# Ordering of the shared edge-mask buffer at the first block boundary, and completion counting for the stores back to the resident state

A Trainium2 kernel in raw Bass, reviewed for correctness before it was run.

## The reference

~~~python
import numpy as np
import jax
import jax.numpy as jnp
def _softmax(x, axis=-1):
    return jax.nn.softmax(x, axis=axis)
def _gelu(x):
    return jax.nn.gelu(x, approximate=True)
def _silu(x):
    return jax.nn.silu(x)
def _sigmoid(x):
    return jax.nn.sigmoid(x)
def _layernorm(x, axis=-1, eps=1e-05):
    m = jnp.mean(x, axis=axis, keepdims=True)
    v = jnp.var(x, axis=axis, keepdims=True)
    return (x - m) / jnp.sqrt(v + eps)
def _scatter_add(tgt, idx, src, axis=0):
    return tgt.at[idx].add(src)
def _segment_sum(src, seg, n):
    return jax.ops.segment_sum(src, seg, n)
kernel_name = 'mk_adj_resnorm_d4_adj_r2_41ba8f'
def setup_inputs(seed: int=0):
    np.random.seed(seed)
    _w = jnp.asarray
    def _rec_inputs():
        import jax
        import jax.numpy as jnp
        _gk = jax.random.key(seed)
        x = 7.22e-05 + 1 * jax.random.normal(jax.random.fold_in(_gk, 1), (32, 256, 256), jnp.float32)
        _w = (1.0 + jnp.arange(256, dtype=jnp.float32)) ** (-0.5)
        _w = _w / _w.mean()
        _pij = jnp.clip(0.015625 * _w[:, None] * _w[None, :], 0.0, 1.0)
        _a = jax.random.uniform(jax.random.fold_in(_gk, 2), (32, 256, 256)) < _pij
        adj = _a.astype(jnp.int32)
        return (x, adj)
    x, adj = _rec_inputs()
    def _L0_gnn_setup():
        import jax, jax.numpy as jnp
        import numpy as np
        NEG_INF = -1000000000.0
        ALPHA = 0.1
        key = jax.random.key(seed)
        k1, k2, k3, k4, k5 = jax.random.split(key, 5)
        B, N, Din, Dout = (8, 1024, 256, 256)
        features = jax.random.normal(k1, (B, N, Din), dtype=jnp.float32)
        graph = jax.random.randint(k2, (B, N, N), 0, 2, dtype=jnp.int64)
        lim_w = 1.414 * np.sqrt(6.0 / (Din + Dout))
        w = jax.random.uniform(k3, (Din, Dout), jnp.float32, -lim_w, lim_w)
        lim_a = 1.414 * np.sqrt(6.0 / (Dout + 1))
        a1 = jax.random.uniform(k4, (Dout, 1), jnp.float32, -lim_a, lim_a)
        a2 = jax.random.uniform(k5, (Dout, 1), jnp.float32, -lim_a, lim_a)
        return {'features': features, 'graph': graph, 'w': w, 'a1': a1, 'a2': a2}
    _L0_gnn_all = _L0_gnn_setup()
    _L0_gnn_in = {k: v for k, v in _L0_gnn_all.items() if k in ('w', 'a1', 'a2')}
    del _L0_gnn_all
    def _L1_gnn_setup():
        import jax, jax.numpy as jnp
        import numpy as np
        L = 3
        D = 256
        B, N = (8, 512)
        EPS = 1e-05
        def layernorm(x, gamma, beta):
            mu = jnp.mean(x, axis=-1, keepdims=True)
            var = jnp.var(x, axis=-1, keepdims=True)
            return (x - mu) * jax.lax.rsqrt(var + EPS) * gamma + beta
        key = jax.random.key(seed)
        ks = jax.random.split(key, 12)
        s = 1.0 / np.sqrt(D)
        node_features = jax.random.normal(ks[0], (B, N, D), dtype=jnp.float32)
        adjacency_matrix = jax.random.randint(ks[1], (B, N, N), 0, 2, dtype=jnp.int32)
        return {'node_features': node_features, 'adjacency_matrix': adjacency_matrix, 'attn_w': jax.random.normal(ks[2], (L, 2 * D), dtype=jnp.float32) * (1.0 / np.sqrt(2 * D)), 'attn_b': jax.random.normal(ks[3], (L,), dtype=jnp.float32) * 0.01, 'W1': jax.random.normal(ks[4], (L, D, 4 * D), dtype=jnp.float32) * s, 'b1': jnp.zeros((L, 4 * D), dtype=jnp.float32), 'W2': jax.random.normal(ks[5], (L, 4 * D, D), dtype=jnp.float32) * (1.0 / np.sqrt(4 * D)), 'b2': jnp.zeros((L, D), dtype=jnp.float32), 'g1': jnp.ones((L, D), dtype=jnp.float32), 'beta1': jnp.zeros((L, D), dtype=jnp.float32), 'g2': jnp.ones((L, D), dtype=jnp.float32), 'beta2': jnp.zeros((L, D), dtype=jnp.float32)}
    _L1_gnn_all = _L1_gnn_setup()
    _L1_gnn_in = {k: v for k, v in _L1_gnn_all.items() if k in ('attn_w', 'attn_b', 'W1', 'b1', 'W2', 'b2', 'g1', 'beta1', 'g2', 'beta2')}
    del _L1_gnn_all
    def _L2_gnn_setup():
        import jax, jax.numpy as jnp
        import numpy as np
        NEG_SLOPE = 0.2
        key = jax.random.key(seed)
        k1, k2, k3, k4, k5 = jax.random.split(key, 5)
        B, N, H = (8, 512, 256)
        node_features = jax.random.normal(k1, (B, N, H), dtype=jnp.float32)
        adjacency_matrix = jax.random.randint(k2, (B, N, N), 0, 2, dtype=jnp.int32)
        scale = 1.0 / np.sqrt(2 * H)
        attn_w_src = jax.random.uniform(k3, (H,), jnp.float32, -scale, scale)
        attn_w_dst = jax.random.uniform(k4, (H,), jnp.float32, -scale, scale)
        attn_b = jax.random.uniform(k5, (1,), jnp.float32, -scale, scale)
        return {'node_features': node_features, 'adjacency_matrix': adjacency_matrix, 'attn_w_src': attn_w_src, 'attn_w_dst': attn_w_dst, 'attn_b': attn_b}
    _L2_gnn_all = _L2_gnn_setup()
    _L2_gnn_in = {k: v for k, v in _L2_gnn_all.items() if k in ('attn_w_src', 'attn_w_dst', 'attn_b')}
    del _L2_gnn_all
    def _L3_gnn_setup():
        import jax, jax.numpy as jnp
        import numpy as np
        ALPHA = 0.2
        K_NUM = 16
        NEG_INF = -9000000000000000.0
        key = jax.random.key(seed)
        k1, k2, k3, k4 = jax.random.split(key, 4)
        B, N, F_in, F_out = (4, 1024, 256, 256)
        h = jax.random.normal(k1, (B, N, F_in), dtype=jnp.float32)
        adj = jax.random.randint(k2, (B, N, N), 0, 2, dtype=jnp.int32)
        def xavier(k, shape, gain=1.414):
            fan_in, fan_out = (shape[0], shape[1])
            bound = gain * np.sqrt(6.0 / (fan_in + fan_out))
            return jax.random.uniform(k, shape, jnp.float32, -bound, bound)
        W = xavier(k3, (F_in, F_out))
        a = xavier(k4, (2 * F_out, 1))
        return {'h': h, 'adj': adj, 'W': W, 'a': a}
    _L3_gnn_all = _L3_gnn_setup()
    _L3_gnn_in = {k: v for k, v in _L3_gnn_all.items() if k in ('W', 'a')}
    del _L3_gnn_all
    return {'x': x, 'adj': adj, 'L0_gnn_w': _L0_gnn_in['w'], 'L0_gnn_a1': _L0_gnn_in['a1'], 'L0_gnn_a2': _L0_gnn_in['a2'], 'L1_gnn_attn_w': _L1_gnn_in['attn_w'], 'L1_gnn_attn_b': _L1_gnn_in['attn_b'], 'L1_gnn_W1': _L1_gnn_in['W1'], 'L1_gnn_b1': _L1_gnn_in['b1'], 'L1_gnn_W2': _L1_gnn_in['W2'], 'L1_gnn_b2': _L1_gnn_in['b2'], 'L1_gnn_g1': _L1_gnn_in['g1'], 'L1_gnn_beta1': _L1_gnn_in['beta1'], 'L1_gnn_g2': _L1_gnn_in['g2'], 'L1_gnn_beta2': _L1_gnn_in['beta2'], 'L2_gnn_attn_w_src': _L2_gnn_in['attn_w_src'], 'L2_gnn_attn_w_dst': _L2_gnn_in['attn_w_dst'], 'L2_gnn_attn_b': _L2_gnn_in['attn_b'], 'L3_gnn_W': _L3_gnn_in['W'], 'L3_gnn_a': _L3_gnn_in['a']}
def reference(x, adj, L0_gnn_w, L0_gnn_a1, L0_gnn_a2, L1_gnn_attn_w, L1_gnn_attn_b, L1_gnn_W1, L1_gnn_b1, L1_gnn_W2, L1_gnn_b2, L1_gnn_g1, L1_gnn_beta1, L1_gnn_g2, L1_gnn_beta2, L2_gnn_attn_w_src, L2_gnn_attn_w_dst, L2_gnn_attn_b, L3_gnn_W, L3_gnn_a):
    import jax
    import jax.numpy as jnp
    def _L0_gnn_ref(features, graph, w, a1, a2):
        import jax, jax.numpy as jnp
        import numpy as np
        NEG_INF = -1000000000.0
        ALPHA = 0.1
        hidden = jnp.einsum('bni,io->bno', features, w)
        s1 = hidden @ a1
        s2 = hidden @ a2
        e = jax.nn.leaky_relu(s1 + jnp.swapaxes(s2, 1, 2), negative_slope=ALPHA)
        e = jnp.where(graph == 0, NEG_INF, e)
        attn = jax.nn.softmax(e, axis=-1)
        h_prime = jnp.einsum('bij,bjo->bio', attn, hidden)
        return jax.nn.elu(h_prime)
    def _L1_gnn_ref(node_features, adjacency_matrix, attn_w, attn_b, W1, b1, W2, b2, g1, beta1, g2, beta2):
        import jax, jax.numpy as jnp
        import numpy as np
        L = 3
        D = 256
        B, N = (8, 512)
        EPS = 1e-05
        def layernorm(x, gamma, beta):
            mu = jnp.mean(x, axis=-1, keepdims=True)
            var = jnp.var(x, axis=-1, keepdims=True)
            return (x - mu) * jax.lax.rsqrt(var + EPS) * gamma + beta
        n = adjacency_matrix.shape[-1]
        mask = adjacency_matrix.astype(jnp.float32) + jnp.eye(n, dtype=jnp.float32) > 0
        x = node_features
        d = x.shape[-1]
        for l in range(attn_w.shape[0]):
            si = x @ attn_w[l, :d]
            sj = x @ attn_w[l, d:]
            scores = si[:, :, None] + sj[:, None, :] + attn_b[l]
            scores = jnp.where(scores >= 0, scores, 0.2 * scores)
            scores = jnp.where(mask, scores, -jnp.inf)
            attn = jax.nn.softmax(scores, axis=-1)
            agg = jnp.einsum('bij,bjd->bid', attn, x)
            h = layernorm(x + agg, g1[l], beta1[l])
            ff = jax.nn.gelu(h @ W1[l] + b1[l], approximate=False) @ W2[l] + b2[l]
            x = layernorm(h + ff, g2[l], beta2[l])
        return x
    def _L2_gnn_ref(node_features, adjacency_matrix, attn_w_src, attn_w_dst, attn_b):
        import jax, jax.numpy as jnp
        import numpy as np
        NEG_SLOPE = 0.2
        B, N, H = node_features.shape
        s_src = jnp.einsum('bnh,h->bn', node_features, attn_w_src)
        s_dst = jnp.einsum('bnh,h->bn', node_features, attn_w_dst)
        scores = s_src[:, :, None] + s_dst[:, None, :] + attn_b[0]
        scores = jax.nn.leaky_relu(scores, negative_slope=NEG_SLOPE)
        adj = adjacency_matrix.astype(jnp.float32) + jnp.eye(N, dtype=jnp.float32)[None]
        scores = jnp.where(adj == 0, -jnp.inf, scores)
        attn = jax.nn.softmax(scores, axis=-1)
        return jnp.einsum('bij,bjh->bih', attn, node_features)
    def _L3_gnn_ref(h, adj, W, a):
        import jax, jax.numpy as jnp
        import numpy as np
        ALPHA = 0.2
        K_NUM = 16
        NEG_INF = -9000000000000000.0
        F_out = W.shape[1]
        Wh = jnp.einsum('bnf,fo->bno', h, W)
        a1, a2 = (a[:F_out, 0], a[F_out:, 0])
        e_src = Wh @ a1
        e_dst = Wh @ a2
        e = e_src[:, :, None] + e_dst[:, None, :]
        e = jnp.where(e > 0, e, ALPHA * e)
        e = jnp.where(adj > 0, e, NEG_INF)
        attention = jax.nn.softmax(e, axis=2)
        topk_vals = jax.lax.top_k(attention, K_NUM)[0]
        kth = topk_vals[:, :, -1:]
        attention = jnp.where(attention < kth, 0.0, attention)
        h_prime = jnp.einsum('bij,bjo->bio', attention, Wh)
        return jax.nn.elu(h_prime)
    x = _layernorm(x + _L0_gnn_ref(x, adj, L0_gnn_w, L0_gnn_a1, L0_gnn_a2), axis=-1)
    x = _layernorm(x + _L1_gnn_ref(x, adj, L1_gnn_attn_w, L1_gnn_attn_b, L1_gnn_W1, L1_gnn_b1, L1_gnn_W2, L1_gnn_b2, L1_gnn_g1, L1_gnn_beta1, L1_gnn_g2, L1_gnn_beta2), axis=-1)
    x = _layernorm(x + _L2_gnn_ref(x, adj, L2_gnn_attn_w_src, L2_gnn_attn_w_dst, L2_gnn_attn_b), axis=-1)
    x = _layernorm(x + _L3_gnn_ref(x, adj, L3_gnn_W, L3_gnn_a), axis=-1)
    return x
_drawn_inputs = setup_inputs
def setup_inputs(seed=0):
    import zlib
    import numpy as np
    out = dict(_drawn_inputs(seed))
    spreads = {'L1_gnn_b1': (0.0, 0.1),
     'L1_gnn_b2': (0.0, 0.1),
     'L1_gnn_g1': (1.0, 0.2),
     'L1_gnn_beta1': (0.0, 0.1),
     'L1_gnn_g2': (1.0, 0.2),
     'L1_gnn_beta2': (0.0, 0.1)}
    factors = {'L1_gnn_attn_b': 64.0, 'L2_gnn_attn_w_src': 3.017}
    for name, (base, spread) in spreads.items():
        noise = np.random.default_rng([zlib.crc32(name.encode()), seed]).standard_normal(out[name].shape)
        drawn = base * np.exp(spread * noise) if base else spread * noise
        out[name] = jnp.asarray(drawn.astype(out[name].dtype))
    for name, factor in factors.items():
        out[name] = (out[name] * factor).astype(out[name].dtype)
    return out
~~~

## The kernel before

This version failed with a data race:

~~~text
RaceCondition: Single-core race (core 0)
READ(adj_mask) without proper synchronization with prior op WRITE(adj_mask) that updates mask_in to 16, but this READ only waited on mask_in >= 0. The prior op is SDMA packets on HWDGE queue of SP (qSPDynamicHW) engines 0,1,2,3,4,5,6,7,8,9,10,11,12,13,14,15 (#140 on engine 0).
Prior Instruction I-255 :  SP DMACopy out=[dt.int8@adj_mask_set:[[1024, 128], [1, 1024]]] in=[dt.int8@edges_set:[[16384, 128], [1, 1024]]] queue=qSPDynamicHW mode=Copy oob_is_err=True cce_op=AluOpType.bypass single_packet=False ant_dge_precooked=False  update:S[mask_in]+=16
Current Instruction I-1006 :  PL TensorScalarAffineSelect out=[dt.int8@loop_mask_set:[[1024, 128], [1, 1024]]] in=[R[Pool_zero], dt.int8@adj_mask_set:[[1024, 128], [1, 1024]]] base=0 pattern=[[0, 2], [128, 2], [-1, 256]] channel_multiplier=1 compare_op=AluOpType.not_equal fill_value=nan  update:S[loops_made]++1
~~~

Parts that the change does not touch are left out, as marked.

~~~python
import concourse.bass as bass
from concourse import mybir
from contextlib import ExitStack
F32 = mybir.dt.float32
F32R = mybir.dt.float32r
I32 = mybir.dt.int32
I8 = mybir.dt.int8
ALU = mybir.AluOpType
ACT = mybir.ActivationFunctionType
P = 128
GRAPHS, N, D = 32, 256, 256
PAIRS = GRAPHS // 2
T = 2 * N // P
KT = D // P
TOK = 2 * N
LAYERS, FF = 3, 1024
FT = FF // P
BLOCKS = 6
UNITS = BLOCKS * PAIRS
FFN = (1, 2, 3)
PROJ = (0, 5)
TOPK = 5
ALPHA = (0.1, 0.2, 0.2, 0.2, 0.2, 0.2)
EPS = 1e-5
BIG = 2.0 ** 64
FFN0 = FFN[0] * PAIRS
LAST = UNITS - PAIRS
V_ATT, V_B1, V_G1, V_BETA1, V_SRC, V_DST, V_ROWS = 0, 12, 36, 42, 48, 50, 52
def graph_stack(nc, x, adj, w0, a0_src, a0_dst, attn_w, attn_b, w1, b1, w2, b2, g1, beta1, g2, beta2,
# ... lines 30 to 33 left out
    x_outer = nc.dram_tensor("x_outer", (P, PAIRS * T, D), F32, kind="Internal").ap()
    w_split = nc.dram_tensor("w_split", (LAYERS, 4, P, KT * FF), F32, kind="Internal").ap()
    ctx = ExitStack()
    with ctx:
        def sb(name, shape, dt=F32):
            return ctx.enter_context(nc.sbuf_tensor(name, shape, dt))
        def sem(name):
            return ctx.enter_context(nc.semaphore(name))
        state = sb("state", [P, PAIRS * T, D])
        edges = sb("edges", [P, PAIRS * T, N], I8)
        w1_hi = sb("w1_hi", [P, KT, FF], F32R)
# ... lines 45 to 71 left out
        act_hi = sb("act_hi", [P, 4, TOK], F32R)
        act_lo = sb("act_lo", [P, 4, TOK], F32R)
        y2 = sb("y2", [P, T, D])
        s_col = sb("s_col", [P, T])
        row_max = sb("row_max", [P, T])
        z_max = sb("z_max", [P, T])
        m_col = sb("m_col", [P, T])
        exp_bias = sb("exp_bias", [P, 2, T])
        row_sum = sb("row_sum", [P, T])
        inv_sum = sb("inv_sum", [P, T])
        top_a = sb("top_a", [P, T, 8])
        top_b = sb("top_b", [P, T, 8])
        stats = [sb(f"stats{i}", [P, T, 6]) for i in range(3)]
        mean_var = [sb(f"mean_var{i}", [P, T, 2]) for i in range(3)]
        var_eps = [sb(f"var_eps{i}", [P, T]) for i in range(3)]
        rstd = [sb(f"rstd{i}", [P, T]) for i in range(3)]
        adj_in = act[:, :, :].bitcast(I32).rearrange("p a (t j) -> p (a t) j", j=N)
        hT = attn[:, :, :].rearrange("p (u a) n -> p u (a n)", u=KT)
        x_saved = values
        neg = y2
        pos = h_res
        bank = [ctx.enter_context(nc.psum_tensor(f"bank{i}", [P, 512], F32)) for i in range(8)]
        TR = bank[0:2]
        ACC = bank[2:4]
        HID = bank[4:8]
        MIXB, S_BANK, D_BANK = HID[0:2], HID[2], HID[3]
        consts_in = sem("consts_in")
        wproj_in = sem("wproj_in")
        chunk_in = [sem(f"chunk_in{i}") for i in range(2)]
        chunk_split = sem("chunk_split")
        chunk_part = sem("chunk_part")
        split_saved = sem("split_saved")
        w1_in = sem("w1_in")
        w2_in = sem("w2_in")
        ident_ready = sem("ident_ready")
        vec_mm = sem("vec_mm")
        vec_ready = sem("vec_ready")
        wa_ready = sem("wa_ready")
        prep_ready = sem("prep_ready")
        bb_ready = sem("bb_ready")
        xs_in = sem("xs_in")
        xm_in = sem("xm_in")
        mask_in = sem("mask_in")
        adj_loaded = sem("adj_loaded")
        mask_made = sem("mask_made")
        loops_made = sem("loops_made")
        edges_saved = sem("edges_saved")
        state_saved = sem("state_saved")
        outer_saved = sem("outer_saved")
        saved_in = sem("saved_in")
        out_saved = sem("out_saved")
        x_turned = sem("x_turned")
        xT_ready = sem("xT_ready")
        scored = sem("scored")
        projected = sem("projected")
        values_ready = sem("values_ready")
        s_ready = sem("s_ready")
        max_ready = sem("max_ready")
        z_ready = sem("z_ready")
        m_ready = sem("m_ready")
        bias_ready = sem("bias_ready")
        exps_done = sem("exps_done")
        weights_made = sem("weights_made")
        inv_ready = sem("inv_ready")
        top_step = sem("top_step")
        attn_ready = sem("attn_ready")
        attn_turned = sem("attn_turned")
        attnT_a = sem("attnT_a")
        attnT_d = sem("attnT_d")
        mixed = sem("mixed")
        elu_parts = sem("elu_parts")
        elu_exp = sem("elu_exp")
        elu_sum = sem("elu_sum")
        y_ready = sem("y_ready")
        stats_done = [sem(f"stats_done{i}") for i in range(3)]
        moments = [sem(f"moments{i}") for i in range(3)]
        var_ready = [sem(f"var_ready{i}") for i in range(3)]
        rstd_ready = [sem(f"rstd_ready{i}") for i in range(3)]
        normed = [sem(f"normed{i}") for i in range(3)]
        n_turned = sem("n_turned")
        hT_ready = sem("hT_ready")
        h_hi_ready = sem("h_hi_ready")
        h_ready = sem("h_ready")
        res_scaled = sem("res_scaled")
        res_ready = sem("res_ready")
        hid_done = sem("hid_done")
        act_ready = sem("act_ready")
        act_hi_ready = sem("act_hi_ready")
        act_split = sem("act_split")
        ff_done = sem("ff_done")
        y2_ready = sem("y2_ready")
        x_scaled = sem("x_scaled")
        x_ready = sem("x_ready")
        outer_added = sem("outer_added")
        taken = sem("taken")
        block = ctx.enter_context(nc.Block())
        def rows(pair):
            return bass.ds(pair * T, T)
        def words(w):
# ... lines 171 to 183 left out
        def drive(eng, step):
            def of(g):
                return int(g // PAIRS) if 0 <= g < UNITS else None
            def straight(k):
                step(k, of(k - 1), of(k), of(k + 1), of(k + 2))
# ... lines 189 to 194 left out
                with eng.Fori(first, PAIRS - 3) as p:
                    step(p + b * PAIRS, b, b, b, b)
                for p in range(PAIRS - 3, PAIRS):
                    straight(b * PAIRS + p)
        def known(g, least=1):
            return not isinstance(g, int) or g >= least
        @block.sync
        def _(sp):
            ld = nc.allow_non_contiguous_dma(reason="small constants")
            ld.__enter__()
            sp.dma_start(x_front[:, :, :], x_t[:, 0:T, :]).then_inc(xs_in, 16)
            for base, src in ((V_ATT, attn_w.rearrange("l (r q) -> (l r) q", q=P)),
                              (V_B1, b1.rearrange("l (r q) -> (l r) q", q=P)),
                              (V_G1, g1.rearrange("l (r q) -> (l r) q", q=P)),
                              (V_BETA1, beta1.rearrange("l (r q) -> (l r) q", q=P)),
                              (V_SRC, l2_src.rearrange("(r q) -> r q", q=P)),
                              (V_DST, l2_dst.rearrange("(r q) -> r q", q=P))):
                sp.dma_start(vec_rows[base:base + src.shape[0], :], src).then_inc(consts_in, 16)
            sp.dma_start(score_b[:, 1:4], attn_b.unsqueeze(0).to_broadcast([P, LAYERS])).then_inc(consts_in, 16)
            sp.dma_start(score_b[:, 4:5], l2_b.unsqueeze(0).to_broadcast([P, 1])).then_inc(consts_in, 16)
            for i, src in enumerate((g1, beta1, g2, beta2)):
                for l in range(LAYERS):
                    sp.dma_start(norm_w[:, l, i, :], src[l:l + 1, :].to_broadcast([P, D])).then_inc(consts_in, 16)
            for l in range(LAYERS):
                sp.dma_start(y[:, l, :], b2[l:l + 1, :].to_broadcast([P, D])).then_inc(consts_in, 16)
            sp.dma_start(w_proj[:, :, :], w0.rearrange("(t p) n -> p t n", p=P)).then_inc(wproj_in, 16)
            for i, src in enumerate((a0_src, a0_dst)):
                sp.dma_start(a_rows[:, i, :], src.rearrange("n o -> o n").to_broadcast([P, D])).then_inc(wproj_in, 16)
            n = 0
            for l in reversed(range(LAYERS)):
                for q in range(4):
                    if n >= 2:
                        sp.wait_ge(chunk_split, n - 1)
                    dst = (h_res, y2)[n % 2]
                    src = w1[l, (q % 2) * P:(q % 2 + 1) * P, :] if q < 2 else \
                        w2[l, (q % 2) * 4 * P:(q % 2 + 1) * 4 * P, :].rearrange("(t p) n -> p t n", p=P)
                    view = dst[:, :, :].rearrange("p t n -> p (t n)") if q < 2 else dst[:, :, :]
                    sp.dma_start(view, src).then_inc(chunk_in[n % 2], 16)
                    n += 1
                if l:
                    sp.wait_ge(chunk_split, n)
                    for i, part in enumerate((w1_hi, w1_lo, w2_hi, w2_lo)):
                        sp.dma_start(w_split[l, i], words(part)).then_inc(split_saved, 16)
            ld.__exit__(None, None, None)
            def load_mask(g, b):
                if known(g):
                    sp.wait_ge(max_ready, g)
                sp.wait_ge(edges_saved, 16 * (g - b * PAIRS + 1))
                sp.sem_inc(taken, 1)
                sp.dma_start(adj_mask[:, :, :], edges[:, rows(g - b * PAIRS), :]).then_inc(mask_in, 16)
            def load_adj(g, b):
                a = proj_unit(g, b)
                if known(a):
                    sp.wait_ge(mask_made, a)
                if b == TOPK and isinstance(g, int):
                    sp.wait_ge(act_split, FT * 3 * PAIRS)
                sp.sem_inc(taken, 1)
                sp.dma_start(adj_in, adj_t[:, rows(g - b * PAIRS), :]).then_inc(adj_loaded, 16)
            def load_x(g, b, dst, done):
                if b > 0:
                    sp.wait_ge(state_saved, (g - PAIRS + 1) * 16)
                sp.sem_inc(taken, 1)
                src = x_t if b == 0 else state
                sp.dma_start(dst[:, :, :], src[:, rows(g - b * PAIRS), :]).then_inc(done, 16)
            def step(k, prev, cur, mid, front):
                if front in PROJ:
                    load_adj(k + 2, front)
                elif front is not None:
                    load_mask(k + 2, front)
                if prev in FFN:
                    if prev == FFN[-1]:
                        sp.wait_ge(normed[2], k - 1 - FFN[-1] * PAIRS + 1)
                    else:
                        sp.wait_ge(x_ready, k - 1 - FFN0 + 1)
                    sp.sem_inc(taken, 1)
                    sp.dma_start(state[:, rows(k - 1 - prev * PAIRS), :], y2[:, :, :]).then_inc(state_saved, 16)
                if cur == FFN[-1]:
                    if known(k, FFN[-1] * PAIRS + 1):
                        sp.wait_ge(outer_added, k - FFN[-1] * PAIRS)
                    else:
                        sp.wait_ge(outer_saved, 16 * PAIRS)
                    sp.sem_inc(taken, 1)
                    sp.dma_start(x_saved[:, :, :], x_outer[:, rows(k - cur * PAIRS), :]).then_inc(saved_in, 16)
                if isinstance(k, int) and cur in FFN and k % PAIRS == 0 and cur != FFN[0]:
                    l = cur - 1
                    sp.wait_ge(ff_done, FT * (k - FFN0))
                    sp.dma_start(words(w2_hi), w_split[l, 2]).then_inc(w2_in, 16)
                    sp.dma_start(words(w2_lo), w_split[l, 3]).then_inc(w2_in, 16)
                if isinstance(k, int) and cur in FFN and k % PAIRS == PAIRS - 1 and cur != FFN[-1]:
                    l = cur
                    sp.wait_ge(split_saved, 16 * 4 * (LAYERS - 1))
                    sp.wait_ge(hid_done, FT * (k - FFN0 + 1))
                    sp.dma_start(words(w1_hi), w_split[l, 0]).then_inc(w1_in, 16)
                    sp.dma_start(words(w1_lo), w_split[l, 1]).then_inc(w1_in, 16)
                if isinstance(k, int) and k == 2 * PAIRS:
                    sp.wait_ge(projected, PAIRS)
                    sp.wait_ge(wa_ready, 2)
                    sp.dma_start(w_proj[:, :, :], w3.rearrange("(t p) n -> p t n", p=P)).then_inc(wproj_in, 16)
                    sp.dma_start(a_rows[:, :, :], a3.rearrange("(h n) o -> o h n", h=2).to_broadcast([P, 2, D]))\
                      .then_inc(wproj_in, 16)
                if front is not None:
                    if known(k + 1, 0):
                        sp.wait_ge(y_ready, k + 2)
                    load_x(k + 2, front, x_mix, xm_in)
                ahead = (k + 3) // PAIRS if isinstance(k, int) else front
                if ahead is not None and (not isinstance(k, int) or k + 3 < UNITS):
                    sp.wait_ge(x_turned, 2 * (k + 3))
                    load_x(k + 3, ahead, x_front, xs_in)
                if mid is not None and mid not in FFN:
                    g = k + 1
                    sp.wait_ge(normed[0], g + 1)
                    sp.sem_inc(taken, 1)
                    where = rows(g - mid * PAIRS)
                    if mid == BLOCKS - 1:
                        sp.dma_start(out_t[:, where, :], y[:, :, :]).then_inc(out_saved, 16)
                    else:
                        sp.dma_start(state[:, where, :], y[:, :, :]).then_inc(state_saved, 16)
                    if mid == 0:
                        sp.dma_start(x_outer[:, where, :], y[:, :, :]).then_inc(outer_saved, 16)
                        sp.wait_ge(loops_made, g + 1)
                        sp.sem_inc(taken, 1)
                        sp.dma_start(edges[:, where, :], loop_mask[:, :, :]).then_inc(edges_saved, 16)
            drive(sp, step)
            sp.wait_ge(out_saved, 16 * PAIRS)
            sp.wait_ge(outer_saved, 16 * PAIRS)
        @block.gpsimd
        def _(pool):
            pool.memset(neg_half[:, :], -0.5)
            pool.memset(ident[:, :], 0.0).then_inc(ident_ready, 1)
            pool.wait_ge(ident_ready, 1)
            pool.affine_select(out=ident[:, :], in_=ident[:, :], compare_op=ALU.not_equal, fill=1.0, base=0,
                               pattern=[[-1, P]], channel_multiplier=1).then_inc(ident_ready, 1)
            pool.wait_ge(ident_ready, 2)
            pool.wait_ge(consts_in, 16 * (8 + 5 * LAYERS))
            pool.tensor_tensor(norm_w[:, :, 1, :], norm_w[:, :, 1, :], y[:, 0:LAYERS, :], ALU.add).then_inc(bb_ready, 1)
            pool.wait_ge(bb_ready, 1)
            def rsqrt(i, n):
                pool.wait_ge(var_ready[i], n + 1)
                pool.tensor_tensor(rstd[i][:, :], var_eps[i][:, :], neg_half[:, :], ALU.pow).then_inc(rstd_ready[i], 1)
            def wide(l, i):
                return norm_w[:, l:l + 1, i, :].to_broadcast([P, T, D])
            def step(k, prev, cur, mid, front):
                if mid == 0:
                    g = k + 1
                    pool.wait_ge(mask_made, g + 1)
                    if known(g):
                        pool.wait_ge(edges_saved, 16 * g)
                    pool.sem_inc(taken, 1)
                    pool.affine_select(out=loop_mask[:, :, :].rearrange("p (b i) j -> p b i j", b=2),
                                       in_=adj_mask[:, :, :].rearrange("p (b i) j -> p b i j", b=2),
                                       compare_op=ALU.not_equal, fill=0.0, base=0,
                                       pattern=[[0, 2], [P, KT], [-1, N]], channel_multiplier=1)\
                        .then_inc(loops_made, 1)
                if prev in FFN:
                    rsqrt(1, k - 1 - FFN0)
                if cur in FFN:
                    f = k - FFN0
                    pool.wait_ge(normed[0], k + 1)
                    if known(f):
                        pool.wait_ge(y2_ready, f)
                    pool.tensor_tensor(h_res[:, :, :], y[:, :, :], wide(cur - 1, 0), ALU.mult).then_inc(res_scaled, 1)
                    pool.wait_ge(res_scaled, f + 1)
                    pool.tensor_tensor(h_res[:, :, :], h_res[:, :, :], wide(cur - 1, 1), ALU.add).then_inc(res_ready, 1)
                if prev in FFN:
                    f = k - 1 - FFN0
                    pool.wait_ge(normed[1], f + 1)
                    pool.tensor_tensor(y2[:, :, :], y2[:, :, :], wide(prev - 1, 2), ALU.mult).then_inc(x_scaled, 1)
                    pool.wait_ge(x_scaled, f + 1)
                    pool.tensor_tensor(y2[:, :, :], y2[:, :, :], wide(prev - 1, 3), ALU.add).then_inc(x_ready, 1)
                    if prev == FFN[-1]:
                        n = k - 1 - prev * PAIRS
                        pool.wait_ge(x_ready, f + 1)
                        pool.wait_ge(saved_in, 16 * (n + 1))
                        pool.tensor_tensor(y2[:, :, :], y2[:, :, :], x_saved[:, :, :], ALU.add).then_inc(outer_added, 1)
                if mid is not None:
                    rsqrt(0, k + 1)
                if prev == FFN[-1]:
                    rsqrt(2, k - 1 - prev * PAIRS)
            drive(pool, step)
        @block.scalar
        def _(act_e):
            act_e.wait_ge(vec_ready, 1)
            def gelu(k, cur, ft):
                f = k - FFN0
                act_e.wait_ge(hid_done, FT * f + ft + 1)
                if ft >= 2 or known(f):
# ... lines 381 to 384 left out
            def exps(g, cur, mid):
                act_e.wait_ge(bias_ready, g + 1)
                if cur in FFN:
                    act_e.wait_ge(h_ready, g - FFN0)
                elif known(g):
                    act_e.wait_ge(attn_turned, 2 * g)
                for t in range(T):
# ... lines 392 to 396 left out
            def copy_xT(g, front):
                for u in range(KT):
                    act_e.wait_ge(x_turned, 2 * g + u + 1)
                    if known(g) and u == 0:
                        act_e.wait_ge(scored, g)
                        if front in PROJ and known(proj_unit(g, front)):
                            act_e.wait_ge(projected, proj_unit(g, front))
                        elif front == 1 and isinstance(g, int):
                            act_e.wait_ge(projected, PAIRS)
                    act_e.activation(xT[:, u, :], TR[u][:, :], ACT.Copy).then_inc(xT_ready, 1)
            def step(k, prev, cur, mid, front):
                g = k + 1
                if cur in FFN:
                    for ft in range(4):
                        gelu(k, cur, ft)
                elif front is not None:
                    copy_xT(k + 2, front)
                if mid is not None:
# ... lines 415 to 424 left out
                if mid in PROJ:
                    act_e.wait_ge(elu_parts, proj_unit(g, mid) + 1)
                    act_e.activation(neg[:, :, :], neg[:, :, :], ACT.Exp).then_inc(elu_exp, 1)
                if cur in FFN and front is not None:
                    copy_xT(k + 2, front)
                if mid in FFN:
                    f = g - FFN0
                    for u in range(KT):
                        act_e.wait_ge(n_turned, 2 * f + u + 1)
# ... lines 434 to 436 left out
                if front in PROJ:
                    a = proj_unit(k + 2, front)
                    act_e.wait_ge(projected, a + 1)
                    if known(k + 2):
                        act_e.wait_ge(mixed, 2 * (k + 2))
                    if front == TOPK and isinstance(k, int):
                        act_e.wait_ge(outer_added, PAIRS)
                    for c in range(2):
# ... lines 445 to 448 left out
        def _(dve):
# ... lines 450 to 478 left out
            for l in reversed(range(LAYERS)):
                for q in range(4):
                    dve.wait_ge(chunk_in[n % 2], 16 * (n // 2 + 1))
                    if q == 0 and l < LAYERS - 1:
                        dve.wait_ge(split_saved, 16 * 4 * (LAYERS - 1 - l))
                    raw = (h_res, y2)[n % 2][:, :, :].rearrange("p t n -> p (t n)")
                    if q < 2:
                        hi, lo = w1_hi[:, q, :], w1_lo[:, q, :]
# ... lines 487 to 510 left out
            def scores(g, cur, mid):
                if mid in PROJ:
                    a = proj_unit(g, mid)
                    dve.wait_ge(adj_loaded, 16 * (a + 1))
                    if known(g):
                        dve.wait_ge(max_ready, g)
                    if mid == 0 and known(g):
                        dve.wait_ge(loops_made, g)
                    dve.tensor_scalar(adj_mask[:, :, :], adj_in, 1.0, -1.0, ALU.is_lt, ALU.mult).then_inc(mask_made, 1)
                dve.wait_ge(scored, g + 1)
# ... lines 521 to 547 left out
            def weights(g, mid):
                dve.wait_ge(exps_done, g + 1)
                if known(g):
                    dve.wait_ge(inv_ready, g)
                for t in range(T):
                    last = dve.scalar_tensor_tensor(out=attn[:, t, :], in0=attn[:, t, :], scalar=1.0, in1=masked[:, t, :],
                                                    op0=ALU.mult, op1=ALU.max, accum_out=row_sum[:, t:t + 1])
                last.then_inc(weights_made, 1)
                dve.wait_ge(weights_made, g + 1)
                if mid == TOPK:
                    n = 3 * (g - LAST)
                    dve.sem_inc(taken, 1)
                    for t in range(T):
                        last = dve.max(top_a[:, t, :], attn[:, t, :])
                    last.then_inc(top_step, 1)
                    dve.wait_ge(top_step, n + 1)
                    dve.sem_inc(taken, 1)
                    for t in range(T):
                        last = dve.match_replace(masked[:, t, :], top_a[:, t, :], attn[:, t, :], -1.0)
                    last.then_inc(top_step, 1)
                    dve.wait_ge(top_step, n + 2)
                    dve.sem_inc(taken, 1)
                    for t in range(T):
                        last = dve.max(top_b[:, t, :], masked[:, t, :])
                    last.then_inc(top_step, 1)
                    dve.wait_ge(top_step, n + 3)
                dve.reciprocal(inv_sum[:, :], row_sum[:, :]).then_inc(inv_ready, 1)
                if mid == TOPK:
                    for t in range(T):
                        last = dve.scalar_tensor_tensor(out=attn[:, t, :], in0=attn[:, t, :], scalar=top_b[:, t, 7:8],
                                                        in1=attn[:, t, :], op0=ALU.is_ge, op1=ALU.mult)
                    last.then_inc(attn_ready, 1)
                else:
                    dve.sem_inc(attn_ready, 1)
            def mix(g, cur, mid):
                dve.wait_ge(attn_turned, 2 * g + 2)
                if known(g):
                    dve.wait_ge(mixed, 2 * g)
                dve.tensor_copy(attnT[:, 1, :, :].rearrange("p a n -> p (a n)"), TR[1][:, :]).then_inc(attnT_d, 1)
                dve.wait_ge(inv_ready, g + 1)
                dve.wait_ge(xm_in, 16 * (g + 1))
                if cur in FFN:
                    dve.wait_ge(res_scaled, g - FFN0)
                elif cur is not None:
                    if cur == BLOCKS - 1:
                        dve.wait_ge(out_saved, 16 * (g - LAST))
                    else:
                        dve.wait_ge(state_saved, 16 * g)
                    if cur == 0:
                        dve.wait_ge(outer_saved, 16 * g)
                if mid in PROJ:
                    a = proj_unit(g, mid)
                    for t in range(T):
                        if t % 2 == 0:
                            dve.wait_ge(mixed, 2 * g + t // 2 + 1)
                        u = MIXB[t // 2][:, (t % 2) * D:(t % 2 + 1) * D]
                        dve.tensor_scalar(pos[:, t, :], u, inv_sum[:, t:t + 1], 0.0, ALU.mult, ALU.max)
                        last = dve.tensor_scalar(neg[:, t, :], u, inv_sum[:, t:t + 1], 0.0, ALU.mult, ALU.min)
                    last.then_inc(elu_parts, 1)
                    dve.wait_ge(elu_exp, a + 1)
                    dve.scalar_tensor_tensor(out=y[:, :, :], in0=neg[:, :, :], scalar=-1.0, in1=pos[:, :, :],
                                             op0=ALU.add, op1=ALU.add).then_inc(elu_sum, 1)
                    dve.wait_ge(elu_sum, a + 1)
                    dve.tensor_tensor(y[:, :, :], y[:, :, :], x_mix[:, :, :], ALU.add).then_inc(y_ready, 1)
                else:
                    for t in range(T):
                        if t % 2 == 0:
                            dve.wait_ge(mixed, 2 * g + t // 2 + 1)
                        last = dve.scalar_tensor_tensor(out=y[:, t, :], in0=MIXB[t // 2][:, (t % 2) * D:(t % 2 + 1) * D],
                                                        scalar=inv_sum[:, t:t + 1], in1=x_mix[:, t, :],
                                                        op0=ALU.mult, op1=ALU.add)
                    last.then_inc(y_ready, 1)
                dve.wait_ge(y_ready, g + 1)
                layer_norm(0, g, y)
                finish(0, g, y)
            def split_h(g):
                f = g - FFN0
                dve.wait_ge(hT_ready, 2 * f + 2)
                if known(f):
                    dve.wait_ge(hid_done, FT * f)
                dve.tensor_copy(h_hi[:, :, :], hT).then_inc(h_hi_ready, 1)
                dve.wait_ge(h_hi_ready, f + 1)
                dve.tensor_tensor(h_lo[:, :, :], hT, h_hi[:, :, :].bitcast(F32), ALU.subtract).then_inc(h_ready, 1)
            def split_act(k, ft):
                f = k - FFN0
                dve.wait_ge(act_ready, FT * f + ft + 1)
                if ft >= 4 or known(f):
                    dve.wait_ge(ff_done, FT * f + ft - 3)
                dve.tensor_copy(act_hi[:, ft % 4, :], act[:, ft % 2, :]).then_inc(act_hi_ready, 1)
                dve.wait_ge(act_hi_ready, FT * f + ft + 1)
                dve.tensor_tensor(act_lo[:, ft % 4, :], act[:, ft % 2, :], act_hi[:, ft % 4, :].bitcast(F32),
                                  ALU.subtract).then_inc(act_split, 1)
            def step(k, prev, cur, mid, front):
                if isinstance(k, int) and k % PAIRS == PAIRS - 2 and 0 < k and k // PAIRS + 1 in range(2, BLOCKS):
                    prepare(k // PAIRS + 1)
                if mid is not None:
                    scores(k + 1, cur, mid)
                f1 = k - 1 - FFN0
                if prev in FFN:
                    dve.wait_ge(ff_done, FT * (f1 + 1))
                    dve.wait_ge(res_ready, f1 + 1)
                    if known(f1):
                        dve.wait_ge(state_saved, 16 * (k - 1))
                    for c in range(2):
                        last = dve.tensor_tensor(y2[:, 2 * c:2 * c + 2, :].rearrange("p a n -> p (a n)"), ACC[c][:, :],
                                                 h_res[:, 2 * c:2 * c + 2, :].rearrange("p a n -> p (a n)"), ALU.add)
                    last.then_inc(y2_ready, 1)
                if cur in FFN:
                    split_act(k, 0)
                    split_act(k, 1)
                if prev in FFN:
                    dve.wait_ge(y2_ready, f1 + 1)
                    layer_norm(1, f1, y2)
                if cur in FFN:
                    split_act(k, 2)
                    split_act(k, 3)
                if prev in FFN:
                    finish(1, f1, y2)
                if mid is not None:
                    weights(k + 1, mid)
                if cur in FFN:
                    for ft in range(4, FT):
                        split_act(k, ft)
                if mid is not None:
                    mix(k + 1, cur, mid)
                if mid in FFN:
                    split_h(k + 1)
                if prev == FFN[-1]:
                    n = k - 1 - prev * PAIRS
                    dve.wait_ge(outer_added, n + 1)
                    layer_norm(2, n, y2)
                    finish(2, n, y2)
            drive(dve, step)
        @block.tensor
        def _(pe):
            pe.wait_ge(ident_ready, 2)
            pe.wait_ge(consts_in, 16 * (8 + 5 * LAYERS))
            pe.transpose(TR[0][:, 0:V_ROWS], vec_rows[:, :], ident[0:V_ROWS, 0:V_ROWS]).then_inc(vec_mm, 1)
            pe.wait_ge(vec_ready, 1)
            def hidden(k, ft):
                f = k - FFN0
                if ft >= 4:
                    pe.wait_ge(act_ready, FT * f + ft - 3)
                if ft == 2:
                    pe.wait_ge(s_ready, k + 2)
                if ft == 3:
                    pe.wait_ge(max_ready, k + 2)
                o = HID[ft % 4][:, :]
                for c in range(KT):
                    col = slice(ft * P, (ft + 1) * P)
# ... lines 698 to 701 left out
            def down(k, ft):
                f = k - FFN0
                pe.wait_ge(act_split, FT * f + ft + 1)
                if ft == 0 and known(f):
                    pe.wait_ge(y2_ready, f)
                for t in range(T):
                    o = ACC[t // 2][:, (t % 2) * D:(t % 2 + 1) * D]
                    col = slice(t * P, (t + 1) * P)
                    pe.matmul(o, act_hi[:, ft % 4, col], w2_hi[:, ft, :], start=(ft == 0 and t % 2 == 0), stop=False,
                              skip_group_check=True)
                    pe.matmul(o, act_hi[:, ft % 4, col], w2_lo[:, ft, :], start=False, stop=False, skip_group_check=True)
# ... lines 713 to 723 left out
            def mix(k, g, cur, mid):
# ... lines 725 to 728 left out
                if cur in FFN:
                    pe.wait_ge(act_ready, FT * (k - FFN0) + 6)
                elif known(g):
                    pe.wait_ge(y_ready, g)
                v = values if mid in PROJ else x_mix
# ... lines 734 to 746 left out
            def score(k, g, cur, front):
                pe.wait_ge(xT_ready, 2 * g + 2)
                if isinstance(g, int) and g % PAIRS == 0:
                    pe.wait_ge(prep_ready, g // PAIRS + 1)
                if cur in FFN:
                    pe.wait_ge(act_ready, FT * (k - FFN0) + FT)
                elif known(g):
                    pe.wait_ge(max_ready, g)
                    pe.wait_ge(s_ready, g)
# ... lines 756 to 762 left out
                if front in PROJ:
                    a = proj_unit(g, front)
                    if known(a):
                        pe.wait_ge(values_ready, 2 * a)
                    if front == TOPK and isinstance(g, int):
                        pe.wait_ge(y2_ready, 3 * PAIRS)
                    for t in range(T):
# ... lines 770 to 772 left out
                    last.then_inc(projected, 1)
            def step(k, prev, cur, mid, front):
                g, g2 = k + 1, k + 2
                if cur in FFN:
                    if isinstance(k, int) and k % PAIRS == 0:
                        if cur == FFN[0]:
                            pe.wait_ge(chunk_split, 4 * LAYERS)
                        else:
                            pe.wait_ge(w1_in, 16 * 2 * (cur - 1))
                    pe.wait_ge(h_ready, k - FFN0 + 1)
                    for ft in range(4):
                        hidden(k, ft)
                    for ft in range(4):
                        hidden(k, ft + 4)
                        if ft == 0 and isinstance(k, int) and k % PAIRS == 0 and cur != FFN[0]:
                            pe.wait_ge(w2_in, 16 * 2 * (cur - 1))
                        down(k, ft)
# ... lines 790 to 815 left out
_INS = ['x', 'adj', 'L0_gnn_w', 'L0_gnn_a1', 'L0_gnn_a2', 'L1_gnn_attn_w', 'L1_gnn_attn_b', 'L1_gnn_W1', 'L1_gnn_b1',
        'L1_gnn_W2', 'L1_gnn_b2', 'L1_gnn_g1', 'L1_gnn_beta1', 'L1_gnn_g2', 'L1_gnn_beta2', 'L2_gnn_attn_w_src',
        'L2_gnn_attn_w_dst', 'L2_gnn_attn_b', 'L3_gnn_W', 'L3_gnn_a']
_OUTS = [((GRAPHS, N, D), 'float32')]
def kernel(**inputs):
# ... lines 821 to 826 left out
    for name in _INS:
        a = _np.ascontiguousarray(inputs[name])
        arrays[f"in_{name}_dram"] = a
        args.append(nc.dram_tensor(f"in_{name}_dram", a.shape, _mybir.dt.from_np(a.dtype), kind="ExternalInput").ap())
    for i, (shape, dtype) in enumerate(_OUTS):
        dt = _mybir.dt.from_np(_np.dtype(dtype))
        args.append(nc.dram_tensor(f"out_{i}_dram", shape, dt, kind="ExternalOutput").ap())
# ... lines 834 to 838 left out
~~~

## The change

The kernel pipelines six graph-attention blocks over sixteen graph pairs with hand-written semaphores. The change makes the mask load for the second block wait until GpSimd has read the last raw mask of the first block. It also replaces the single `state_saved` count with `y_saved` for stores from `y` and `y2_saved` for stores from `y2`. Each reload of `state` and each reuse of a store buffer can then wait for exactly the store that it depends on.

~~~diff
--- before.py
+++ after.py
@@ -115,9 +115,10 @@
         adj_loaded = sem("adj_loaded")
         mask_made = sem("mask_made")
         loops_made = sem("loops_made")
         edges_saved = sem("edges_saved")
-        state_saved = sem("state_saved")
+        y_saved = sem("y_saved")
+        y2_saved = sem("y2_saved")
         outer_saved = sem("outer_saved")
         saved_in = sem("saved_in")
         out_saved = sem("out_saved")
         x_turned = sem("x_turned")
@@ -238,8 +239,10 @@
             ld.__exit__(None, None, None)
             def load_mask(g, b):
                 if known(g):
                     sp.wait_ge(max_ready, g)
+                if b == 1 and isinstance(g, int):
+                    sp.wait_ge(loops_made, min(g, PAIRS))
                 sp.wait_ge(edges_saved, 16 * (g - b * PAIRS + 1))
                 sp.sem_inc(taken, 1)
                 sp.dma_start(adj_mask[:, :, :], edges[:, rows(g - b * PAIRS), :]).then_inc(mask_in, 16)
             def load_adj(g, b):
@@ -250,10 +253,12 @@
                     sp.wait_ge(act_split, FT * 3 * PAIRS)
                 sp.sem_inc(taken, 1)
                 sp.dma_start(adj_in, adj_t[:, rows(g - b * PAIRS), :]).then_inc(adj_loaded, 16)
             def load_x(g, b, dst, done):
-                if b > 0:
-                    sp.wait_ge(state_saved, (g - PAIRS + 1) * 16)
+                if b - 1 in FFN:
+                    sp.wait_ge(y2_saved, (g - PAIRS - FFN0 + 1) * 16)
+                elif b > 0:
+                    sp.wait_ge(y_saved, (y_store(g - PAIRS, b - 1) + 1) * 16)
                 sp.sem_inc(taken, 1)
                 src = x_t if b == 0 else state
                 sp.dma_start(dst[:, :, :], src[:, rows(g - b * PAIRS), :]).then_inc(done, 16)
             def step(k, prev, cur, mid, front):
@@ -266,9 +271,9 @@
                         sp.wait_ge(normed[2], k - 1 - FFN[-1] * PAIRS + 1)
                     else:
                         sp.wait_ge(x_ready, k - 1 - FFN0 + 1)
                     sp.sem_inc(taken, 1)
-                    sp.dma_start(state[:, rows(k - 1 - prev * PAIRS), :], y2[:, :, :]).then_inc(state_saved, 16)
+                    sp.dma_start(state[:, rows(k - 1 - prev * PAIRS), :], y2[:, :, :]).then_inc(y2_saved, 16)
                 if cur == FFN[-1]:
                     if known(k, FFN[-1] * PAIRS + 1):
                         sp.wait_ge(outer_added, k - FFN[-1] * PAIRS)
                     else:
@@ -307,9 +312,9 @@
                     where = rows(g - mid * PAIRS)
                     if mid == BLOCKS - 1:
                         sp.dma_start(out_t[:, where, :], y[:, :, :]).then_inc(out_saved, 16)
                     else:
-                        sp.dma_start(state[:, where, :], y[:, :, :]).then_inc(state_saved, 16)
+                        sp.dma_start(state[:, where, :], y[:, :, :]).then_inc(y_saved, 16)
                     if mid == 0:
                         sp.dma_start(x_outer[:, where, :], y[:, :, :]).then_inc(outer_saved, 16)
                         sp.wait_ge(loops_made, g + 1)
                         sp.sem_inc(taken, 1)
@@ -591,9 +596,9 @@
                 elif cur is not None:
                     if cur == BLOCKS - 1:
                         dve.wait_ge(out_saved, 16 * (g - LAST))
                     else:
-                        dve.wait_ge(state_saved, 16 * g)
+                        dve.wait_ge(y_saved, 16 * (y_store(g - 1, cur) + 1))
                     if cur == 0:
                         dve.wait_ge(outer_saved, 16 * g)
                 if mid in PROJ:
                     a = proj_unit(g, mid)
@@ -646,9 +651,9 @@
                 if prev in FFN:
                     dve.wait_ge(ff_done, FT * (f1 + 1))
                     dve.wait_ge(res_ready, f1 + 1)
                     if known(f1):
-                        dve.wait_ge(state_saved, 16 * (k - 1))
+                        dve.wait_ge(y2_saved, 16 * f1)
                     for c in range(2):
                         last = dve.tensor_tensor(y2[:, 2 * c:2 * c + 2, :].rearrange("p a n -> p (a n)"), ACC[c][:, :],
                                                  h_res[:, 2 * c:2 * c + 2, :].rearrange("p a n -> p (a n)"), ALU.add)
                     last.then_inc(y2_ready, 1)
~~~

## The check

The check is the build for the chip, then a run in the instruction-level simulator with its race detector on. The run must end, and the outputs must be finite and agree with the reference within bounds. The ways it can end:

A. it passes
B. a data race: two accesses to the same memory (SBUF, PSUM or DRAM) that nothing orders, a PSUM bank conflict among them
C. a semaphore race: a wait that different increments can meet, or an increment or clear that is not ordered with a wait and can change what the wait sees
D. deadlock or hang: instructions wait on each other for ever, whether the build finds the cycle, the simulator stops, or the run times out
E. NaN or inf turns up in an output or on the way
F. wrong values: finite, but they differ from the reference by more than the check allows
G. a read of memory that was never written or still holds another tile's data, or an access out of bounds
H. the build refuses the kernel: no space, an operand or instruction that the hardware rules do not allow, or a check of the builder such as low-precision accumulation
I. the chip stops the program with an error

## The review, before the run

Notation: unit g is pair g%16 of block g//16. Step k handles units k-1 to k+2.

**Reported race on `adj_mask`.** Block 0's mask is written by VectorE (`mask_made`). VectorE reads it up to `max_ready`, and GpSimd's `affine_select` reads it up to `loops_made`.
- The first DMA overwrite is `load_mask(16, 1)` at k=14. It now waits `loops_made >= min(16, 16)` as well as `max_ready >= 16`, so both readers are covered.
- k=14 and k=15 are unrolled steps, so `isinstance(g, int)` holds. Loop trips with symbolic g come later in SP order and need no repeat.
- Inside block 0, `dve.wait_ge(loops_made, g)` already guards the overwrite.

**Deadlock from the new wait.**
- `loops_made` 16 needs GpSimd step 14, which needs `mask_made` 16 and `edges_saved` 240.
- Unit 15's adjacency is loaded in SP step 13, and unit 14's edge store is issued at the end of SP step 13.
- Both precede the wait. `max_ready >= 16` already required the same VectorE progress, so there is no cycle.

**Why the split is needed.** SP stores unit k-1 from `y2`, then unit k+1 from `y`. Around k=63 the order is 62, 64, 63, 65, so the old total did not name a unit.

**`y_saved`.** The `y` stores into `state` are units 0–15 and 64–79.
- The waits are consistent if `y_store(g, 0)=g` and `y_store(g, 4)=g-48`.
- `mix(16)` then waits 256, `mix(65)` waits 272 and `mix(80)` waits 512. The total is 32 stores, or 512.
- `mix(64)` has `cur=3` and uses `res_scaled >= 48`. No `y` store is in flight then.
- Each store follows `normed[0]`, which follows VectorE's wait for the previous store. Only one increment is in flight.

**`y2_saved`.** Units 16–63 give 48 stores, or 768.
- VectorE waits `16 * f1` before rewriting `y2`, so one store is in flight.
- `load_x` for blocks 2–4 waits `(g-32+1)*16`: 16 for g=32, 528 for g=64, 768 for g=79. SP issued each of those stores about a block earlier.

**A guard lost by the split.** The old VectorE waits in block 4 also covered the last `y2` store (unit 63). VectorE's own last `y2_saved` wait is 16*47.
- `neg` aliases `y2` and is next written in `mix(80)`.
- SP waits 768 before loading `x_mix` for unit 79, and VectorE waits `xm_in >= 16*80` in `mix(79)`. The order holds transitively through that DMA.

**`state` overwrite against reads.** Stores of unit u follow `normed` or `x_ready`, which depend on `x_mix` and `x_front` of that unit having arrived. This is safe.

**Other aliases.**
- `adj_in` over `act`: the block 5 load waits `act_split >= 384`.
- `x_saved` over `values`: ScalarE waits `outer_added >= 16`.
- `pos` over `h_res`: its last use, at step 64, precedes block 5.
- ACC in block 5: PE waits `y2_ready >= 48`.

**Edges.** `loop_mask` is not rewritten before `edges_saved`, and `load_mask` waits for the right row. The affine pattern puts zero exactly on the diagonal.

**Numerics.** The change does not alter any arithmetic. In the top-16 step, zeros or uniform rows make the threshold keep everything, which matches the reference.

**Least trust.**
- `y_store` is called in two places, but neither the visible code nor the diff defines it. Hunk offsets show that nothing was added near the helpers, so it must already stand in a left-out part, probably lines 171–183 beside `proj_unit`. If it is missing or numbers block 4 differently, the build or the waits break.
- The previous run stopped at the boundary between blocks 0 and 1. Later transitions, such as `prepare` for later blocks, the weight reloads and the handover from block 3 to 4, have not been exercised by the failure shown. Their visible waits close.

Chances: A 0.59, B 0.15, C 0.04, D 0.05, E 0.02, F 0.05, G 0.02, H 0.07, I 0.01.

Forecast: A.

## The result

The version passed the check.

## Why

**The reported race.** The failing run names a write of `adj_mask` that brings `mask_in` to 16, so it is the first mask load, `load_mask(16, 1)`, which SP issues in step 14. The reader is the Pool `affine_select`. Before VectorE writes a mask for unit g it waits `dve.wait_ge(loops_made, g)`, so `max_ready` at 16 implies only that `loops_made` has reached 15. The read for unit 15 need not have finished, or even begun, when the DMA wrote.

The new line `sp.wait_ge(loops_made, min(g, PAIRS))` asks for 16 when g is 16, and that read is then finished. Steps 14 and 15 are unrolled, so g is an integer there, and SP's later loads follow in its order. A bound of `PAIRS - 1` would have left the race. In blocks 1 to 4 GpSimd does not read `adj_mask`, so the later loads need no further wait on it.

The wait adds no cycle. Unit 15's adjacency load (SP step 13) and unit 14's edge store (end of SP step 13) stand before it in SP's order. They are the last things that VectorE and GpSimd need from SP to reach `loops_made` 16.

**The split of `state_saved`.** Near the end of block 3, SP stores the units in the order 62, 64, 63, 65. With one count, the old wait `16 * (k - 1)` at step 64 asked for 63 stores. Unit 64's store from `y` could supply an increment while unit 62's store from `y2` was still in flight.

The old count also held a deadlock.
- In VectorE's step 64, `mix(65)` comes first, then `layer_norm(2, n, y2)` and `finish(2, n, y2)` with n = 15.
- In SP's step 64, the store of unit 63 comes first, behind `sp.wait_ge(normed[2], ...)` at 16. The store of unit 65 follows.
- `mix(65)` waited `state_saved` at 16*65. Only units 0 to 62 and 64 could have been stored, which is 64 stores.
- The 65th, unit 63, waited on work that VectorE places after `mix(65)`.

A version with the new mask wait but one count was not run. By this count it could not have finished.

With `y_saved`, `mix(65)` needs only stores from `y`. Units 0 to 15 and unit 64 make 17, all issued by SP's step 63. A `y_store` that returned more than 16 for unit 64 would have hung there.

**`y2`.** Before it rewrites `y2`, VectorE waits `dve.wait_ge(y2_saved, 16 * f1)`, which covers stores 0 to f1-1. One less would have let the tensor add overwrite a store in flight.

The last store, unit 63, has no such direct wait before `neg`, an alias of `y2`, is written in `mix(80)`. The order comes through SP. `load_x` for unit 79 waits `y2_saved` at 48*16 = 768 before it issues `x_mix`, and `mix(79)` waits `xm_in` at 16*80.

**What stays open.** One passing run covers both edits together, so it does not show what each does alone. The body of `y_store` is left out. The pass shows that it is defined, and the counts bound its value at unit 64.

## On a chip

A run on a chip is not shown. The Trainium skill's "ScalarE: Activation LUTs" measures `Exp` at up to 165 ULP off, so a weight close to the sixteenth largest in the last block could fall on the other side of `ALU.is_ge`; nothing shown tells whether the simulator models that error. Real DMA and engine timing is also untested, though the waits traced above do not rest on timing.

## The review in hindsight

The forecast was right. The deciding step tied the report to `load_mask(16, 1)`, saw that the new wait reaches 16 and covers the GpSimd reader, and then showed that the adjacency load and the edge store which `loops_made` 16 needs are issued before SP blocks. The count of 32 stores from `y` and 48 from `y2`, with one of each in flight, closed the second half. The path from `y2_saved` 768 through `xm_in` to `mix(80)` closed the least obvious alias. The remark that `y_store` must already exist, drawn from the hunk offsets, held.

There is one real flaw. The review found the order "62, 64, 63, 65" and concluded only that "the old total did not name a unit". It then wrote that "The old VectorE waits in block 4 also covered the last `y2` store (unit 63)", as if that had been a useful guard. It did not put a number on the first of those waits. At `mix(65)` it asked for 65 stores, and unit 63's store waited on `normed[2]`, which VectorE reaches only after `mix(65)`. The old guard was a deadlock that the earlier run had not reached. The forecast does not change, but that wait had to change, so the split was not merely tidier.

## What to carry to other kernels

When a buffer passes from one pipeline phase to the next, list every engine that read it in the old phase and check that the first overwrite waits for the last read of each; here the wait covered VectorE and missed GpSimd. When two store streams share one completion semaphore, write out the issue order at each phase boundary and test every wait value against it, because the same total can be met too early or never. The Trainium skill's "DMA: Bandwidth & Descriptors" advises one semaphore per in-flight slot rather than one per stream. After a split, look for buffers that the old shared count protected by accident, and find the line that now orders them.
